# A change to a kernel

A Trainium2 kernel in raw Bass. Each change is traced through the code before it is run; then its result is given, and at the end why.

## The inputs

From the reference program:

~~~python
kernel_name = 'mk_seq_postln_d2_jaxref_r8_f1d74d'
~~~

The reference program's inputs, by name, type and shape:

~~~text
L0_attn_hidden_states: float32 [2, 2048, 128]
L0_attn_conv_w: float32 [128, 4]
L0_attn_Wq: float32 [128, 64]
L0_attn_Wk: float32 [128, 64]
L0_attn_Wv: float32 [128, 128]
L0_attn_Wb: float32 [128, 4]
L0_attn_Wg: float32 [128, 128]
L0_attn_norm_w: float32 [32]
L0_attn_Wo: float32 [128, 128]
L0_ffn_gate_w: float32 [128, 8]
L0_ffn_w1: float32 [8, 128, 512]
L0_ffn_b1: float32 [8, 512]
L0_ffn_w2: float32 [8, 512, 128]
L0_ffn_b2: float32 [8, 128]
L1_attn_wq_w: float32 [128, 128]
L1_attn_wq_b: float32 [128]
L1_attn_wk_w: float32 [128, 128]
L1_attn_wk_b: float32 [128]
L1_attn_wv_w: float32 [128, 128]
L1_attn_wv_b: float32 [128]
L1_attn_wo_w: float32 [128, 128]
L1_attn_wo_b: float32 [128]
L1_ffn_Wr: float32 [128, 8]
L1_ffn_br: float32 [8]
L1_ffn_W1: float32 [8, 128, 256]
L1_ffn_W3: float32 [8, 128, 256]
L1_ffn_W2: float32 [8, 256, 128]
~~~

## The kernel

This version passes the check below. Parts that the changes do not touch are left out, as marked.

~~~python
from contextlib import ExitStack
import concourse.bass as bass
from concourse import mybir
F32 = mybir.dt.float32
U32 = mybir.dt.uint32
I32 = mybir.dt.int32
ALU = mybir.AluOpType
ACT = mybir.ActivationFunctionType
AX = mybir.AxisListType
P = 128
B, L, D = 2, 2048, 128
BLOCKS = B * L // P
PER = BLOCKS // B
H, DK, DV = 4, 16, 32
QK = H * DK
CH = 32
SUB = 16
NC = P // CH
KC = 3
WID = 2 * QK + 2 * D + H
RW = DV + DK
# ... lines 22 to 29 left out
def give_back(nc, but=()):
    with nc.Block() as block:
        @block.gpsimd
        def _(pool):
            nc.clear_and_free_semaphores([s for s in TAKEN if all(s is not b for b in but)])
    TAKEN[:] = but
def run_steps(eng, steps, step):
    step(0, True, False)
    with eng.Fori(1, steps - 1) as t:
        step(t, False, False)
    step(steps - 1, False, True)
TW = RW + CH
GROUPS = B * PER // 4
QKW = 2 * QK
MAGIC = 1597463007.0
def blocks_of(g):
    n = (g % B) * PER + 4 * (g // B)
    return slice(n, n + 4)
def steps_of(t, g):
    return t[:, 4 * (g // B):4 * (g // B) + 4, g % B]
def span_of(g):
    at = (g % B) * L + (g // B) * 512
    return slice(at, at + 512)
NEWTON = 12
def newton(pool, y, t, x, done, base):
    for i in range(0, NEWTON, 4):
        if i:
            pool.wait_ge(done, base + i)
        pool.tensor_tensor(t, y, y, ALU.mult).then_inc(done, 1)
        pool.wait_ge(done, base + i + 1)
        pool.tensor_tensor(t, t, x, ALU.mult).then_inc(done, 1)
        pool.wait_ge(done, base + i + 2)
        pool.tensor_scalar(t, t, -0.5, 1.5, ALU.mult, ALU.add).then_inc(done, 1)
        pool.wait_ge(done, base + i + 3)
        pool.tensor_tensor(y, y, t, ALU.mult).then_inc(done, 1)
def stage_project(nc, io, sb):
    with ExitStack() as st:
        def tmp(name, shp):
            return st.enter_context(nc.sbuf_tensor(name, shp, F32))
        def sem(name):
            return take(nc, name)
        def bank(name, shp):
            return st.enter_context(nc.psum_tensor(name, shp, F32))
        x, vk, kq, kqT, gk, gateT, mb, ident = (sb[n] for n in ("r", "vk", "kq", "kqT", "gk", "gateT", "mb", "ident"))
        mask_s, eye, ones_h = sb["mask_s"], sb["eye"], sb["ones_h"]
        xT = tmp("xT", [D, B, KC + L])
        conv, hT = [tmp(f"conv{i}", [D, 512]) for i in range(2)], [tmp(f"hT{i}", [D, 512]) for i in range(2)]
        wall, cw = tmp("wall", [D, WID]), tmp("cw", [D, KC + 1])
        sq = tmp("sq", [P, 4, QKW])
        n2, rn, nt = (tmp(n, [P, 4 * 2 * H]) for n in ("n2", "rn", "nt"))
        kqr = [tmp(f"kqr{i}", [P, 4, QKW]) for i in range(2)]
        kqn = [tmp(f"kqn{i}", [P, 4, 2, H, CH]) for i in range(2)]
        th, beta = tmp("th", [P, 4, H]), tmp("beta", [P, 4, H])
        ga, gb = tmp("ga", [P, 4, H, SUB]), tmp("gb", [P, 4, H, SUB])
        a16 = [tmp(f"a16_{i}", [P, 4, H, SUB]) for i in range(2)]
        cau4, sub8, cau = tmp("cau4", [P, NC, CH]), tmp("sub8", [P, NC, 2]), tmp("cau", [P, CH])
        psX, psV, psG, psE = bank("psX", [P, 4, P]), bank("psV", [P, 4, D]), bank("psG", [P, 512]), bank("psE", [P, 2, 2, P])
# ... lines 87 to 97 stand in the diff
        def kq_of(g):
            return psP[:, :, 0:2 * (QKW + H)].rearrange("p a (j c) -> p a j c", j=2)
        with nc.Block() as block:
            @block.sync
            def _(sp):
                for g in range(2):
                    sp.dma_start(x[:, blocks_of(g)], x_dram[:, g % B, g // B]).then_inc(x_in[g], 16)
                sp.dma_start(cw[:, :], io["L0_conv_w"][:, :]).then_inc(cw_in, 16)
                for n, c in (("L0_Wk", 0), ("L0_Wq", QK), ("L0_Wb", QKW), ("L0_Wv", QKW + H), ("L0_Wg", QKW + H + D)):
                    sp.dma_start(wall[:, c:c + io[n].shape[1]], io[n][:, :]).then_inc(w_in, 16)
                for g in range(2, GROUPS):
                    sp.dma_start(x[:, blocks_of(g)], x_dram[:, g % B, g // B]).then_inc(x_in[g], 16)
                for g in range(GROUPS):
                    sp.wait_ge(a_done, g + 1)
                    sp.dma_start(a_dram[:, blocks_of(g)], a16[g % 2][:, :, :, :].rearrange("p n h c -> p n (h c)")).then_inc(stored[g % 2], 16)
                for i in range(2):
                    sp.wait_ge(stored[i], 16 * GROUPS // 2)
            @block.gpsimd
            def _(pool):
                made = 0
                def keep_where(ap, base, pattern, mult, op=ALU.is_ge, fill=0.0):
                    nonlocal made
                    pool.wait_ge(const, made)
                    pool.affine_select(out=ap, in_=ap, compare_op=op, fill=fill, base=base, pattern=pattern,
                                       channel_multiplier=mult).then_inc(const, 1)
                    made += 1
                pool.memset(ident[:, :], 0.0).then_inc(const, 1)
                pool.memset(cau4[:, :, :], 1.0).then_inc(const, 1)
                pool.memset(sub8[:, :, :], 1.0).then_inc(const, 1)
                pool.memset(ones_h[:, :], 1.0 / DV).then_inc(const, 1)
                pool.memset(xT[:, :, 0:KC], 0.0).then_inc(const, 1)
                for i in range(2):
                    pool.memset(kqn[i][:, :, :, :, :], 0.0).then_inc(const, 1)
                made = 7
                keep_where(ident[:, :], 0, [[-1, P]], 1, ALU.not_equal, 1.0)
                keep_where(cau4[:, :, :], 0, [[-CH, NC], [0, CH]], 1)
                keep_where(cau4[:, :, :], 0, [[CH, NC], [1, CH]], -1)
                keep_where(sub8[:, :, :], 0, [[-CH, NC], [-SUB, 2]], 1)
                keep_where(sub8[:, :, :], SUB - 1, [[CH, NC], [SUB, 2]], -1)
                keep_where(ones_h[:, :], 0, [[-DV, H]], 1)
                keep_where(ones_h[:, :], DV - 1, [[DV, H]], -1)
                def scale_rows(g):
                    s = blocks_of(g)
                    pool.wait_ge(g_sb, 2 * g + 2)
                    pool.tensor_tensor(ga[:, :, :, :], steps_of(gk, g)[:, :, :, 0:SUB], spread(mb[:, s, :, 0], SUB), ALU.mult).then_inc(a_step, 1)
                    pool.tensor_tensor(gb[:, :, :, :], steps_of(gk, g)[:, :, :, SUB:CH], spread(mb[:, s, :, 1], SUB), ALU.mult).then_inc(a_step, 1)
                    if g >= 2:
                        pool.wait_ge(stored[g % 2], 16 * (g // 2))
                    pool.wait_ge(a_step, 2 * g + 2)
                    pool.tensor_tensor(a16[g % 2][:, :, :, :], ga[:, :, :, :], gb[:, :, :, :], ALU.add).then_inc(a_done, 1)
                    pool.wait_ge(a_done, g + 1)
                for g in range(GROUPS + 2):
                    if g < GROUPS:
# ... lines 151 to 158 stand in the diff
                                           spread(beta[:, :, :].rearrange("p n h -> p (n h)"), 2),
                                           mask_s[:, :].unsqueeze(1).broadcast_to([P, 4 * H, 2]), ALU.mult).then_inc(b_step, 1)
                        pool.wait_ge(b_step, 2 * g + 2)
                    if 1 <= g <= GROUPS:
                        pool.wait_ge(normed, g)
                        pool.tensor_copy(steps_of(vk, g - 1)[:, :, :, DV:RW], kqn[(g - 1) % 2][:, :, 0, :, 0:DK]).then_inc(k_copied, 1)
                    if g >= 2:
                        scale_rows(g - 2)
            @block.tensor
            def _(pe):
                def x_up(g):
                    pe.wait_ge(x_in[g], 16)
                    if g:
                        pe.wait_ge(xT_sb, g)
                    for k in range(4):
                        mm = nc.tensor.transpose(psX[:, k], x[:, blocks_of(g)][:, k], ident[:, :])
                    mm.then_inc(xT_ps, 1)
                def project(g):
                    pe.wait_ge(h_done, g + 1)
                    if g:
                        pe.wait_ge(raw, g)
                        pe.wait_ge(tanhed, g)
                        pe.wait_ge(v_done, g)
                    h = hT[g % 2]
                    for k in range(4):
                        c = (k % 2) * (QKW + H)
                        nc.tensor.matmul(psP[:, k // 2, c:c + QKW + H], h[:, k * P:(k + 1) * P], wall[:, 0:QKW + H],
                                         start=True, stop=True)
                        mm = nc.tensor.matmul(psV[:, k], h[:, k * P:(k + 1) * P], wall[:, QKW + H:QKW + H + D],
                                              start=True, stop=True)
                    mm.then_inc(proj, 1)
                    if g:
                        pe.wait_ge(gate_done, g)
                    nc.tensor.matmul(psG[:, :], wall[:, QKW + H + D:WID], h[:, :], start=True, stop=True).then_inc(gate_ps, 1)
                def kq_up(g, half):
                    pe.wait_ge(normed, g + 1)
                    if 2 * g + half:
                        pe.wait_ge(kq_sb, 2 * g + half)
                    for k in range(2):
                        for a in range(2):
                            mm = nc.tensor.transpose(psE[:, k, a], kqn[g % 2][:, 2 * half + k, a].rearrange("p h c -> p (h c)"), ident[:, :])
                    mm.then_inc(kq_ps, 1)
                def scores(g, pair):
                    pe.wait_ge(kq_sb, 2 * g + 2)
                    if 2 * g + pair:
                        pe.wait_ge(g_sb, 2 * g + pair)
                        pe.wait_ge(m_sb, 2 * g + pair)
                    for k in range(4):
                        n = blocks_of(g).start + k
                        for c in range(NC):
                            for i in range(2):
                                rows = slice((2 * pair + i) * CH, (2 * pair + i) * CH + DK)
                                mm = nc.tensor.matmul(psF[c * CH:(c + 1) * CH, i, k * 2 * CH:(k + 1) * 2 * CH],
                                                      kqT[rows, n, 0, c * CH:(c + 1) * CH], kqT[rows, n, :, c * CH:(c + 1) * CH],
                                                      start=True, stop=True)
                    mm.then_inc(f_ps, 1)
                pe.wait_ge(const, 14)
                x_up(0)
                x_up(1)
                pe.wait_ge(w_in, 16 * 5)
                for g in range(GROUPS + 2):
                    if g + 2 < GROUPS:
                        x_up(g + 2)
                    if g < GROUPS:
                        project(g)
                    if 1 <= g <= GROUPS:
                        kq_up(g - 1, 0)
                    if g >= 2:
                        scores(g - 2, 0)
                    if 1 <= g <= GROUPS:
                        kq_up(g - 1, 1)
                    if g >= 2:
                        scores(g - 2, 1)
            @block.scalar
            def _(act):
                def copy_x(g):
                    act.wait_ge(xT_ps, g + 1)
                    act.activation(xT[:, g % B, KC + 512 * (g // B):KC + 512 * (g // B + 1)], psX[:, :, :].rearrange("p k l -> p (k l)"),
                                   ACT.Copy).then_inc(xT_sb, 1)
                def copy_kq(g, half):
                    act.wait_ge(kq_ps, 2 * g + half + 1)
                    n = blocks_of(g).start + 2 * half
                    act.activation(kqT[:, n:n + 2], psE[:, :, :, :], ACT.Copy).then_inc(kq_sb, 1)
                def copy_scores(g, pair):
# ... lines 243 to 252 stand in the diff
                            act.wait_ge(gate_ps, g - 1)
                        act.activation(hT[g % 2][:, :], conv[g % 2][:, :], ACT.Silu).then_inc(h_done, 1)
                    if g + 2 < GROUPS:
                        copy_x(g + 2)
                    if g < GROUPS:
                        act.wait_ge(proj, g + 1)
                        if g:
                            act.wait_ge(sums, g)
                        act.activation(sq[:, :, :].rearrange("p (a j) c -> p a j c", a=2), kq_of(g)[:, :, :, 0:QKW], ACT.Square).then_inc(squared, 1)
                        if g >= 2:
                            act.wait_ge(normed, g - 1)
                        act.activation(kqr[g % 2][:, :, :].rearrange("p (a j) c -> p a j c", a=2), kq_of(g)[:, :, :, 0:QKW], ACT.Copy).then_inc(raw, 1)
                        if g:
                            act.wait_ge(b_step, 2 * g - 1)
                        act.activation(th[:, :, :].rearrange("p (a j) h -> p a j h", a=2), kq_of(g)[:, :, :, QKW:QKW + H], ACT.Tanh, scale=0.5).then_inc(tanhed, 1)
                        act.activation(steps_of(vk, g)[:, :, :, 0:DV], psV[:, :, :].rearrange("p n (h c) -> p n h c", h=H), ACT.Copy).then_inc(v_done, 1)
                        act.wait_ge(gate_ps, g + 1)
# ... lines 270 to 276 stand in the diff
                    if 1 <= g <= GROUPS:
                        copy_kq(g - 1, 1)
                    if g >= 2:
                        copy_scores(g - 2, 1)
            @block.vector
# ... lines 282 to 293 stand in the diff
                    dve.wait_ge(squared, g + 1)
                    nc.vector.tensor_reduce(n2[:, :], sq[:, :, :].rearrange("p n (h c) -> p (n h) c", c=DK), AX.X, ALU.add).then_inc(sums, 1)
                    dve.wait_ge(sums, g + 1)
# ... lines 297 to 307 stand in the diff
                        .then_inc(normed, 1)
                def mask_scores(g, pair):
                    dve.wait_ge(g_sb, 2 * g + pair + 1)
                    for i in range(2):
                        ins = nc.vector.tensor_tensor(steps_of(kq, g)[:, :, 2 * pair + i, DK:RW], psF[:, i, 0:4 * 2 * CH].rearrange("p (k a l) -> p k a l", k=4, a=2)[:, :, 1],
                                                      cau[:, :].unsqueeze(1).broadcast_to([P, 4, CH]), ALU.mult)
                    ins.then_inc(m_sb, 1)
                dve.wait_ge(const, 14)
                nc.vector.tensor_reduce(cau[:, :], cau4[:, :, :].rearrange("p c l -> p l c"), AX.X, ALU.add).then_inc(masks, 1)
                nc.vector.tensor_reduce(mask_s[:, :], sub8[:, :, :].rearrange("p c l -> p l c"), AX.X, ALU.add).then_inc(masks, 1)
                nc.vector.tensor_reduce(eye[:, :], ident[:, :].rearrange("p (c l) -> p l c", c=NC), AX.X, ALU.add).then_inc(masks, 1)
                dve.wait_ge(masks, 3)
                dve.wait_ge(cw_in, 16)
                convolve(0)
                for g in range(GROUPS + 2):
                    if 1 <= g <= GROUPS:
# ... lines 324 to 333 stand in the diff
def stage_invert(nc, io, sb):
    SU = CH // SUB
    with ExitStack() as st:
        def tmp(name, shp):
            return st.enter_context(nc.sbuf_tensor(name, shp, F32))
        def sem(name):
            return take(nc, name)
        w_raw, of_head, tri2 = tmp("l_w_raw", [D, 4, D]), tmp("l_of_head", [P, NH]), tmp("l_tri2", [P, 2, LC])
        l_in, l_const, l_masks, l_ps = sem("l_in"), sem("l_const"), sem("l_masks"), sem("l_ps")
        psW = st.enter_context(nc.psum_tensor("l_psW", [P, 4, P], F32))
        wT, b_q, b_k, b_v, b_o, tri, of_j, of_jd, b_qj, S = (sb["l_" + n] for n in (
            "wT", "b_q", "b_k", "b_v", "b_o", "tri", "of_j", "of_jd", "b_qj", "S"))
        A, T, TT = tmp("i_A", [P, SU, SUB, H, SUB]), tmp("i_T", [P, SU, H, SUB, SUB]), tmp("i_TT", [P, SU, SUB, H, SUB])
        A2 = tmp("i_A2", [P, SU, H, SUB, SUB])
        prod = tmp("i_prod", [P, SU * H * 64])
        a_turned = sem("a_turned")
        a_in, t_set, step, turned, stored, back = (sem(n) for n in ("a_in", "t_set", "i_step", "turned", "i_stored", "i_back"))
        a_view, t_view = (t[:, :, :, :, :].rearrange("p s h i j -> p (s h) i j") for t in (A2, T))
        by_head = [A[:, s].rearrange("p i h j -> p h i j") for s in range(SU)]
        with nc.Block() as block:
            @block.sync
            def _(sp):
                sp.dma_start(A[:, :, :, :, :].rearrange("p s i h j -> p (s i h j)"), io["a_dram"].rearrange("(p i) c -> p (i c)", i=CH)).then_inc(a_in, 16)
                for i, n in enumerate(("wq", "wk", "wv", "wo")):
                    sp.dma_start(w_raw[:, i], io[f"L1_{n}_w"][:, :]).then_inc(l_in, 16)
                sp.dma_start(b_q[:, :], io["L1_wq_b"].rearrange("(n a) -> n a", a=1)).then_inc(l_in, 16)
                sp.dma_start(b_k[:, :], io["L1_wk_b"].rearrange("(n a) -> n a", a=1)).then_inc(l_in, 16)
                sp.dma_start(b_v[:, :], io["L1_wv_b"].rearrange("(a e) -> a e", a=1).broadcast_to([P, D])).then_inc(l_in, 16)
                sp.dma_start(b_o[:, :], io["L1_wo_b"].rearrange("(a e) -> a e", a=1).broadcast_to([P, D])).then_inc(l_in, 16)
                t_out = io["t_dram"].rearrange("(p s j) c -> p s (j c)", s=SU, j=SUB)
                sp.wait_ge(turned, SU)
                sp.dma_start(t_out, TT[:, :, :, :, :].rearrange("p s j h i -> p s (j h i)")).then_inc(stored, 16)
                sp.wait_ge(stored, 16)
                sp.dma_start(sb["tinv"][:, :, :], io["t_dram"].rearrange("(n p) c -> p n c", p=P)).then_inc(back, 16)
                sp.wait_ge(back, 16)
                sp.wait_ge(l_in, 16 * 8)
            @block.gpsimd
            def _(pool):
                pool.memset(T[:, :, :, :, :], 0.0).then_inc(t_set, 1)
                pool.wait_ge(t_set, 1)
                pool.memset(T[:, :, :, :, :].rearrange("p s h i j -> p (s h) (i j)")[:, :, 0:SUB * SUB:SUB + 1], 1.0).then_inc(t_set, 1)
                pool.memset(tri2[:, :, :], 1.0).then_inc(l_const, 1)
                pool.memset(of_head[:, :], 1.0).then_inc(l_const, 1)
                for ap, base, pattern, mult, at in ((tri2[:, :, :], 0, [[-LC, 2], [0, LC]], 1, 2), (of_head[:, :], 0, [[-DH, NH]], 1, 2),
                                                    (tri2[:, :, :], 0, [[LC, 2], [1, LC]], -1, 3), (of_head[:, :], DH - 1, [[DH, NH]], -1, 4)):
                    pool.wait_ge(l_const, at)
                    pool.affine_select(out=ap, in_=ap, compare_op=ALU.is_ge, fill=0.0, base=base, pattern=pattern,
                                       channel_multiplier=mult).then_inc(l_const, 1)
                pool.memset(S[:, :, 1, 3, 1], 0.0)
            @block.tensor
            def _(pe):
                pe.wait_ge(l_in, 16 * 8)
                for i in range(4):
                    mm = nc.tensor.transpose(psW[:, i], w_raw[:, i], sb["ident"][:, :])
                mm.then_inc(l_ps, 1)
            @block.scalar
            def _(act):
                act.wait_ge(a_in, 16)
                act.activation(A2[:, 0], by_head[0], ACT.Copy).then_inc(a_turned, 1)
                act.wait_ge(l_ps, 1)
                act.activation(wT[:, :, :].rearrange("p a d -> p (a d)"), psW[:, :, :].rearrange("p a d -> p (a d)"), ACT.Copy)
                act.wait_ge(step, 2 * (SUB - 1))
                act.activation(TT[:, 0], T[:, 0].rearrange("p h i j -> p j h i"), ACT.Copy).then_inc(turned, 1)
# ... lines 397 to 421 left out
def stage_delta(nc, io, sb):
    with ExitStack() as st:
        def tmp(name, shp):
            return st.enter_context(nc.sbuf_tensor(name, shp, F32))
        def sem(name):
            return take(nc, name)
        def bank(name, shp):
            return st.enter_context(nc.psum_tensor(name, shp, F32))
        vk, kq, kqT, gk, mb, tinv, oT = (sb[n] for n in ("vk", "kq", "kqT", "gk", "mb", "tinv", "oT"))
# ... lines 431 to 436 left out
        S = tmp("S", [P, NC, B, DV])
        psY, psZ = bank("d_psY", [P, B * H, RW]), bank("d_psZ", [P, B * H, RW])
        psC, psS, psO = bank("d_psC", [P, NC, 512]), bank("d_psS", [P, B, DV]), bank("d_psO", [P, B, P])
        vk_in, kq_in, gk_in, y_ps, y_sb, z_ps, z_sb, w_ps, uw_done, c_ps, on_done, mt_done, qe_done, s_ps, s_sb, o_ps, o_done, const = (
            sem(n) for n in ("vk_in", "kq_in", "gk_in", "y_ps", "y_sb", "z_ps", "z_sb", "w_ps", "uw_done", "c_ps", "on_done",
                             "mt_done", "qe_done", "s_ps", "s_sb", "o_ps", "o_done", "d_const"))
        passed = sem("passed")
        expanded = [sem(f"expanded{i}") for i in range(2)]
        def row(c):
            return slice(c * CH, (c + 1) * CH)
        def key(c):
            return slice(c * CH, c * CH + DK)
        def wide(t):
            return t[:, 0:B * H * RW].rearrange("p (h c) -> p h c", c=RW)
        with nc.Block() as block:
            @block.sync
            def _(sp):
                for t in range(PER):
# ... lines 455 to 462 left out
                    sp.dma_start(kq_now[:, :, :].rearrange("p h c -> p (h c)"), kq[:, t].rearrange("p b h c -> p (b h c)")).then_inc(kq_in, 16)
                sp.wait_ge(kq_in, 16 * PER)
            @block.gpsimd
            def _(pool):
                pool.memset(S[:, 0], 0.0).then_inc(const, 1)
                pool.memset(mt[:, :, :, :], 0.0).then_inc(const, 1)
                pool.memset(uw[:, :], 0.0).then_inc(const, 1)
# ... lines 470 to 479 left out
            def _(pe):
# ... lines 481 to 506 left out
                def per_chunk(t, start):
# ... lines 508 to 514 left out
                    for b in range(B):
                        for h in range(H):
# ... lines 517 to 520 left out
                            for c in range(NC):
                                nc.tensor.matmul(psC[row(h), c, b * P + RW + CH:b * P + RW + 2 * CH], uw[row(c), at:at + DV], kq_now[row(c), bh, DK:RW],
# ... lines 523 to 544 left out
                pe.wait_ge(const, 3)
# ... lines 546 to 561 left out
            def _(act):
                for t in range(PER):
# ... lines 564 to 566 left out
                    act.activation(wide(y0), psY[:, :, :], ACT.Copy).then_inc(y_sb, 1)
                    act.wait_ge(z_ps, t + 1)
                    act.activation(wide(zz), psZ[:, :, :], ACT.Copy, scale=mask_s[:, 1:2]).then_inc(z_sb, 1)
# ... lines 570 to 573 left out
                    act.activation(on[t % 2][:, :, :, :], psC[:, :, 0:B * P].rearrange("p c (b l) -> p c b l", b=B)[:, :, :, RW:RW + 2 * CH], ACT.Copy)\
                        .then_inc(on_done, 1)
            @block.vector
            def _(dve):
# ... lines 578 to 589 left out
                dve.wait_ge(const, 3)
                dve.sem_inc(s_sb, 1)
                dve.sem_inc(o_done, 1)
                for t in range(PER + 1):
# ... lines 594 to 606 left out
                    if t < PER:
# ... lines 608 to 611 left out
                        nc.vector.tensor_tensor(mt[:, :, :, 0:DK], eye[:, 0:DK].unsqueeze(1).unsqueeze(1).broadcast_to([P, NC, B, DK]),
                                                c_out[:, :, :, 0:DK], ALU.subtract).then_inc(mt_done, 1)
                        q = kqT[:, t:t + PER + 1:PER, 1].rearrange("p b (c l) -> p c b l", c=NC)
                        nc.vector.tensor_tensor(qe[:, :, :, :].rearrange("p b c l -> p c b l"), q, c_out[:, :, :, DK:RW], ALU.subtract)\
                            .then_inc(qe_done, 1)
def stage_close_delta(nc, io, sb, w, v, router, w_in, v_in, router_in):
    with ExitStack() as st:
        def tmp(name, shp):
            return st.enter_context(nc.sbuf_tensor(name, shp, F32))
        def sem(name):
            return take(nc, name)
# ... lines 623 to 628 left out
        ms, rs, nt = (tmp(f"c_{n}", [P, BLOCKS, H]) for n in ("ms", "rs", "nt"))
        psM = [bank(f"c_psM{i}", [P, 4, H]) for i in range(2)]
        psB, psO = [bank(f"c_psB{i}", [P, 512]) for i in range(2)], [bank(f"c_psO{i}", [P, 4, D]) for i in range(2)]
        o_in, router_set, squared, m_ps, m_sb, guess, root, spread_ps, gated, scaled, o_ps, r_done, wn_done = (sem(f"c_{n}") for n in (
            "o_in", "router_set", "squared", "m_ps", "m_sb", "guess", "root", "spread_ps", "gated", "scaled", "o_ps", "r_done", "wn_done"))
        widened = sem("c_widened")
# ... lines 635 to 637 left out
        with nc.Block() as block:
# ... lines 639 to 655 left out
            def _(act):
                def widen(g):
                    act.wait_ge(root, NEWTON * g + NEWTON)
                    if g >= 2:
                        act.wait_ge(spread_ps, g - 1)
                    act.activation(wide[g % 2][:, :, :, :], spread(rs[:, blocks_of(g), :], DV), ACT.Copy).then_inc(widened, 1)
                for g in range(GROUPS):
# ... lines 663 to 667 left out
                widen(GROUPS - 1)
            @block.gpsimd
            def _(pool):
# ... lines 671 to 678 left out
                for g in range(GROUPS):
                    s = blocks_of(g)
                    pool.wait_ge(guess, g + 1)
                    flat = lambda t: t[:, s, :].rearrange("p n h -> p (n h)")
                    newton(pool, flat(rs), flat(nt), flat(ms), root, NEWTON * g)
                    if g + 1 < GROUPS:
                        gate(g + 1)
            @block.tensor
            def _(pe):
# ... lines 688 to 711 left out
                for g in range(GROUPS + 1):
                    if g + 1 < GROUPS:
                        squares(g + 1)
                    if g < GROUPS:
# ... lines 716 to 719 left out
            def _(dve):
                def mean(g):
# ... lines 722 to 725 left out
                    nc.vector.tensor_scalar(rs[:, s].bitcast(I32), ms[:, s].bitcast(I32), -0.5, MAGIC, ALU.mult, ALU.add).then_inc(guess, 1)
                def scale(g):
# ... lines 728 to 739 left out
                for g in range(GROUPS + 1):
                    if g + 1 < GROUPS:
                        mean(g + 1)
                    if g < GROUPS:
                        scale(g)
# ... lines 745 to 748 left out
def stage_norm(nc, io, sb, tag, router=None, router_in=None, routed=None, pending=()):
    ways, outs = routed if routed is not None else (0, None)
    with ExitStack() as st:
        def tmp(name, shp):
            return st.enter_context(nc.sbuf_tensor(f"{tag}_{name}", shp, F32))
        def sem(name):
            return take(nc, f"{tag}_{name}")
        def sems(name):
            return [sem(f"{name}{b}") for b in range(B)]
        r, x, xT, ident = sb["r"], sb["x"], sb.get("xT"), sb["ident"]
# ... lines 759 to 774 left out
        with nc.Block() as block:
# ... lines 776 to 835 left out
            def _(act):
                def step(t, first, last):
# ... lines 838 to 842 left out
                    if router is not None:
                        for b in range(B):
                            act.wait_ge(t_ps[b], t + 1)
                            act.activation(xs[b][:, :, :].rearrange("p k l -> p (k l)"), psT[b][:, :], ACT.Copy).then_inc(t_sb[b], 1)
                            if xT is not None:
                                act.activation(xT[:, bass.ds(512 * t + b * L, 512)], psT[b][:, :], ACT.Copy).then_inc(t_out[b], 1)
                        for b in range(B):
                            act.activation(x[:, group(t, b)], xn[b][:, :, :], ACT.Copy).then_inc(copied[b], 1)
# ... lines 851 to 875 left out
            else:
# ... lines 877 to 881 left out
                def _(pe):
                    if router_in is not None:
                        pe.wait_ge(router_in, 32)
                    def step(t, first, last):
                        for b in range(B):
                            if not first:
                                pe.wait_ge(t_out[b] if xT is not None else t_sb[b], t)
# ... lines 889 to 906 left out
def newton_dve(dve, y, t, x, done, base):
    for i in range(0, 9, 3):
        if i:
            dve.wait_ge(done, base + i)
        dve.tensor_tensor(t, y, y, ALU.mult).then_inc(done, 1)
        dve.wait_ge(done, base + i + 1)
        dve.scalar_tensor_tensor(t, t, -0.5, x, ALU.mult, ALU.mult).then_inc(done, 1)
        dve.wait_ge(done, base + i + 2)
        dve.scalar_tensor_tensor(y, t, 1.5, y, ALU.add, ALU.mult).then_inc(done, 1)
    dve.wait_ge(done, base + 9)
TILES = (B * L + E * (P - 1)) // P
def stage_single(nc, io, sb, tag, w_in, wa, wb, b2):
# ... lines 919 to 925 left out
    with ExitStack() as st:
        def tmp(name, shp, dt=F32):
            return st.enter_context(nc.sbuf_tensor(f"{tag}_{name}", shp, dt))
        def sem(name):
            return take(nc, f"{tag}_{name}")
# ... lines 931 to 936 left out
        before, ones = tmp("before", [P, P], F16), tmp("ones", [P, P], F16)
# ... lines 938 to 949 left out
        xT = [tmp(f"xT{i}", [D, P]) for i in range(2)]
# ... lines 951 to 955 left out
        ve, rs, nt = (tmp(n, [P, TILES]) for n in ("ve", "rs", "nt"))
# ... lines 957 to 959 left out
        const, step, exped, weighed, selected, counted, upto_done, placed, hot, found, decoded, numbered, packed, read, stored = (sem(n) for n in (
            "const", "step", "exped", "weighed", "selected", "counted", "upto_done", "placed", "hot", "found", "decoded", "numbered", "packed",
            "read", "stored"))
        b1_in, b1_ps, b1_done, y_done, rooted = (sem(n) for n in ("b1_in", "b1_ps", "b1_done", "y_done", "rooted"))
        up_in = [sem(f"up_in{i}") for i in range(WDEEP)]
        row_in = [sem(f"row_in{i}") for i in range(ROWS)]
        x_ps, x_sb, h_ps, h_done, y_ps, z_done, root, n_done, sent = (sem(n) for n in (
            "x_ps", "x_sb", "h_ps", "h_done", "y_ps", "z_done", "root", "n_done", "sent"))
# ... lines 968 to 977 left out
        with nc.Block() as block:
            @block.sync
            def _(sp):
                sp.dma_start(b1_rows[:, :], io["L0_ffn_b1"].rearrange("e (f p) -> (e f) p", p=P)).then_inc(b1_in, 16)
                sp.wait_ge(weighed, 1)
                sp.wait_ge(const, 2)
# ... lines 984 to 999 left out
            def _(pool):
# ... lines 1001 to 1010 left out
                pool.memset(pack[:, :], 0.0).then_inc(const, 1)
                pool.wait_ge(const, 1)
                pool.affine_select(out=before[:, :], in_=before[:, :], compare_op=ALU.is_ge, fill=0.0, base=-1, pattern=[[1, P]],
                                   channel_multiplier=-1)
                pool.affine_select(out=tri[:, :], in_=tri[:, :], compare_op=ALU.is_ge, fill=0.0, base=-1, pattern=[[1, BLOCKS + 1]],
                                   channel_multiplier=-1).then_inc(const, 1)
                for j in range(PACK):
                    pool.wait_ge(const, 2 + j)
                    pool.affine_select(out=pack[:, :], in_=pack[:, :], compare_op=ALU.not_equal, fill=float(E ** j), base=-j,
                                       pattern=[[-PACK, WORDS]], channel_multiplier=1).then_inc(const, 1)
# ... lines 1021 to 1037 left out
            def _(pe):
                pe.wait_ge(b1_in, 16)
                nc.tensor.transpose(psY[0][:, 0:E * NF], b1_rows[:, :], ident[0:E * NF, 0:E * NF]).then_inc(b1_ps, 1)
                pe.wait_ge(const, 2 + PACK)
# ... lines 1042 to 1061 left out
                def up(g):
                    pe.wait_ge(x_sb, g + 1)
                    pe.wait_ge(up_in[g % WDEEP], 16 * (g // WDEEP) + 16)
                    if g >= 3:
                        pe.wait_ge(h_done, NF * (g - 2))
                    for f in range(NF):
                        mm = nc.tensor.matmul(psH[g % 3][:, f], up_w[g % WDEEP][:, f * P:(f + 1) * P], xT[g % 2][:, :], start=True, stop=True)
                    mm.then_inc(h_ps, 1)
                def down(g, who):
                    pe.wait_ge(h_done, NF * g + NF)
# ... lines 1072 to 1090 left out
            def _(act):
# ... lines 1092 to 1094 left out
                act.activation(b1[:, :], psY[0][:, 0:E * NF], ACT.Copy).then_inc(b1_done, 1)
                def copy_x(g):
# ... lines 1097 to 1099 left out
                    act.activation(xT[g % 2][:, :], psX[:, 0:P], ACT.Copy).then_inc(x_sb, 1)
                def gelu(g):
# ... lines 1102 to 1105 left out
                    for f in range(NF):
                        act.activation(hT[g % DEEP][:, f], psH[g % 3][:, f], ACT.Gelu, bias=b1[:, bass.ds(who * NF + f, 1)]).then_inc(h_done, 1)
# ... lines 1108 to 1116 left out
            def _(dve):
# ... lines 1118 to 1124 left out
                dve.wait_ge(const, 2 + PACK)
# ... lines 1126 to 1171 left out
                def roots(m):
# ... lines 1173 to 1175 left out
                    newton_dve(v, rs[:, s], nt[:, s], ve[:, s], root, 9 * m)
# ... lines 1177 to 1183 left out
def stage_attend(nc, io, sb, router, br_in):
    C, R = LC, 4
    NJ = NH // R
    UNITS = 2 * R
    G = GROUPS
    with ExitStack() as st:
        def tmp(name, shp):
            return st.enter_context(nc.sbuf_tensor(f"l_{name}", shp, F32))
        def sem(name):
            return take(nc, f"l_{name}")
# ... lines 1194 to 1196 left out
        wT, b_q, b_k, b_v, b_o, tri, of_j, of_jd, b_qj, vw, S = (sb["l_" + n] for n in (
            "wT", "b_q", "b_k", "b_v", "b_o", "tri", "of_j", "of_jd", "b_qj", "vw", "S"))
        xT, xs, z, oT = tmp("xT", [D, 4, P]), tmp("xs", [D, 4, P]), tmp("z", [P, 4, D]), tmp("oT", [D, 4, 2, C])
# ... lines 1200 to 1211 left out
        row_in = [sem(f"row_in{g}") for g in range(G)]
        x_ps, x_sb, xb_done, q_ps, k_ps, k_sb, kt_ps, kt_sb, v_ps, v_sb = (sem(n) for n in (
            "x_ps", "x_sb", "xb_done", "q_ps", "k_ps", "k_sb", "kt_ps", "kt_sb", "v_ps", "v_sb"))
        a_ps, a_sb, d_ps, d_sb, s_sb, q_half, o_ps, o_sb, y_ps, z_done, stat, var, rooted, inv, shifted, xn_done, t_ps, t_sb, l_ps, l_sb = (sem(n) for n in (
# ... lines 1216 to 1230 left out
        with nc.Block() as block:
# ... lines 1232 to 1252 left out
            def _(pe):
# ... lines 1254 to 1260 left out
                def queries(g):
                    pe.wait_ge(x_sb, g + 1)
                    nc.tensor.matmul(flat(psR[0][:, :, :]), wT[:, 0], flat(xT[:, :, :]), start=True, stop=True).then_inc(q_ps, 1)
                def keys(g):
                    pe.wait_ge(q_half, g + 1)
                    nc.tensor.matmul(flat(psR[0][:, :, :]), wT[:, 1], flat(xT[:, :, :]), start=True, stop=True).then_inc(k_ps, 1)
# ... lines 1267 to 1275 left out
                def values(g):
                    pe.wait_ge(k_sb, g + 1)
                    for k in range(4):
                        mm = nc.tensor.matmul(psR[0][:, k], xT[:, k], wT[:, 2], start=True, stop=True)
# ... lines 1280 to 1381 left out
            def _(act):
                def copy_x(g):
                    act.wait_ge(x_ps, g + 1)
                    act.activation(flat(xT[:, :, :]), flat(psR[0][:, :, :]), ACT.Copy).then_inc(x_sb, 1)
                def copy_q(g):
# ... lines 1387 to 1392 left out
                    for j in range(NJ):
                        ins = act.activation(qm[g % 2][:, :, j], psR[0][:, :, :].rearrange("p k (c l) -> p (k c) l", l=C), ACT.Identity,
                                             scale=of_j[:, j:j + 1], bias=b_qj[:, j:j + 1])
# ... lines 1396 to 1399 left out
                def copy_kt(g):
                    act.wait_ge(kt_ps, g + 1)
                    act.activation(flat(kt[g % 2][:, :, :]), flat(psR[1][:, :, :]), ACT.Copy).then_inc(kt_sb, 1)
                def copy_out(g):
                    act.wait_ge(o_ps, 2 * g + 2)
                    act.activation(oT[:, :, :, :].rearrange("p k c l -> p c k l"), psO[:, :, 0:4 * C].rearrange("p c (k l) -> p c k l", k=4),
                                   ACT.Copy).then_inc(o_sb, 1)
                def root(g):
                    act.wait_ge(var, g + 1)
                    act.activation(sd[:, :], ve[:, :], ACT.Sqrt).then_inc(rooted, 1)
                def normalise(g):
                    act.wait_ge(shifted, g + 1)
                    act.wait_ge(xb_done, g + 1)
                    for k in range(4):
                        act.activation(xe[:, blocks_of(g).start + k, 0:D], z[:, k], ACT.Identity, scale=rstd[:, k:k + 1], bias=shift[:, k:k + 1]).then_inc(xn_done, 1)
                def copy_normed(g):
                    act.wait_ge(t_ps, g + 1)
                    act.activation(flat(xs[:, :, :]), flat(psR[1][:, :, :]), ACT.Copy).then_inc(t_sb, 1)
# ... lines 1418 to 1421 left out
                for g in range(G + 2):
# ... lines 1423 to 1435 left out
                    if 1 <= g <= G:
                        root(g - 1)
            @block.vector
            def _(dve):
                v = nc.vector
                def mask_scores(g, pair):
                    n = R * (2 * g + pair)
                    if g:
                        dve.wait_ge(o_ps, 2 * g + pair - 1)
                    for r in range(R):
                        dve.wait_ge(a_ps, n + r + 1)
                        v.tensor_tensor(A[pair][:, r].rearrange("p k j l -> p (k j) l"), psA[r][:, :, :].rearrange("p k (j l) -> p (k j) l", l=C),
                                        tri[:, :].unsqueeze(1).broadcast_to([P, 2 * NJ, C]), ALU.mult).then_inc(a_sb, 1)
# ... lines 1449 to 1492 left out
                for g in range(G + 2):
# ... lines 1494 to 1496 left out
                    if now:
                        mask_scores(g, 0)
                        keep_deltas(g)
                        add_states(g)
                        mask_scores(g, 1)
# ... lines 1502 to 1509 left out
def stage_chain(nc, io, sb, tag, v_in, br_in, wac, wb):
# ... lines 1511 to 1519 left out
    with ExitStack() as st:
        def tmp(name, shp, dt=F32):
            return st.enter_context(nc.sbuf_tensor(f"{tag}_{name}", shp, dt))
        def sem(name):
            return take(nc, f"{tag}_{name}")
        def sems(name, n=2):
            return [sem(f"{name}{i}") for i in range(n)]
# ... lines 1527 to 1539 left out
        before, ones = tmp("before", [P, P], F16), tmp("ones", [P, P], F16)
# ... lines 1541 to 1554 left out
        xT = sb["spare"][:, 0:B * L].rearrange("p (t l) -> p t l", l=P)
# ... lines 1556 to 1562 left out
        const, step, exped, owned, recip, g_step, weighed, stored = (sem(n) for n in (
            "const", "step", "exped", "owned", "recip", "g_step", "weighed", "stored"))
        selected, counted, upto_done, placed, split, hot, hot_col, found, decoded, present, based, numbered, worded, read = (sem(n) for n in (
            "selected", "counted", "upto_done", "placed", "split", "hot", "hot_col", "found", "decoded", "present", "based", "numbered", "worded", "read"))
        row_in, up_in = sems("row_in", ODD), sems("up_in", WDEEP)
        x_ps, x_sb, h_ps, silu, h_done, y_ps, z_done, var, rooted, shifted, n_done, sent = (sem(n) for n in (
            "x_ps", "x_sb", "h_ps", "silu", "h_done", "y_ps", "z_done", "var", "rooted", "shifted", "n_done", "sent"))
# ... lines 1570 to 1587 left out
        with nc.Block() as block:
# ... lines 1589 to 1603 left out
            def _(pool):
                pool.iota(rank[:, :], pattern=[[-1, E]], base=E, channel_multiplier=0, allow_small_or_imprecise_dtypes=True)
                at = 0
                pool.memset(holds[:, :, :], 0.0).then_inc(const, 1)
# ... lines 1608 to 1624 left out
                pool.iota(tile_hi[:, :], pattern=[[0, 1]], base=P, channel_multiplier=P, allow_small_or_imprecise_dtypes=True).then_inc(const, 1)
                pool.wait_ge(const, 2)
                pool.affine_select(out=before[:, :], in_=before[:, :], compare_op=ALU.is_ge, fill=0.0, base=-1, pattern=[[1, P]],
                                   channel_multiplier=-1)
                pool.affine_select(out=tri[:, :], in_=tri[:, :], compare_op=ALU.is_ge, fill=0.0, base=-1, pattern=[[1, BLOCKS + 1]],
                                   channel_multiplier=-1).then_inc(const, 1)
# ... lines 1631 to 1638 left out
                pool.memset(nth[:, :], 0.0).then_inc(const, 1)
# ... lines 1640 to 1658 left out
                def root(t):
# ... lines 1660 to 1672 left out
                for t in range(BLOCKS + 1):
# ... lines 1674 to 1676 left out
                    if t < BLOCKS:
                        root(t)
# ... lines 1679 to 1682 left out
            def _(pe):
# ... lines 1684 to 1688 left out
                def up(i, t):
                    pe.wait_ge(x_sb, min(i // 2, BLOCKS - 1) + 1)
                    pe.wait_ge(up_in[i % WDEEP], 16 * (i // WDEEP) + 16)
                    if i >= 3:
                        pe.wait_ge(h_done, i - 2)
                    for f in range(UPS):
                        mm = nc.tensor.matmul(psH[i % 3][:, f], up_w[i % WDEEP][:, f * P:(f + 1) * P],
                                              xT[:, bass.ds(t, 1)].rearrange("p a l -> p (a l)"), start=True, stop=True)
                    mm.then_inc(h_ps, 1)
                def down(i, at):
                    e = (at + E - 1) & (E - 1)
                    pe.wait_ge(h_done, i + 1)
# ... lines 1701 to 1706 left out
                pe.wait_ge(const, 4)
# ... lines 1708 to 1747 left out
            def _(act):
                def copy_x(t):
                    act.wait_ge(x_ps, t + 1)
                    act.activation(xT[:, t], psX[:, 0:P], ACT.Copy).then_inc(x_sb, 1)
                def gate(i):
                    act.wait_ge(h_ps, i + 1)
                    if i >= 2:
                        act.wait_ge(h_done, i - 1)
                    act.activation(pre[i % 2][:, :, :], psH[i % 3][:, 0:NF], ACT.Silu).then_inc(silu, 1)
                def normalise(t):
                    act.wait_ge(shifted, t + 1)
                    act.activation(row[:, t, 0:D], row[:, t, 0:D], ACT.Identity, scale=rs[:, t:t + 1], bias=shift[:, t:t + 1]).then_inc(n_done, 1)
# ... lines 1760 to 1772 left out
            def _(dve):
# ... lines 1774 to 1789 left out
                dve.wait_ge(const, 1)
# ... lines 1791 to 1799 left out
                dve.wait_ge(const, 4)
# ... lines 1801 to 1843 left out
                def multiply(i):
# ... lines 1845 to 1847 left out
                    v.tensor_tensor(hT[i % DEEP][:, :, :], pre[i % 2][:, :, :], psH[i % 3][:, NF:2 * NF], ALU.mult).then_inc(h_done, 1)
# ... lines 1849 to 1871 left out
def build(nc, io):
# ... lines 1873 to 1875 left out
    with ExitStack() as ctx:
# ... lines 1877 to 1886 left out
        with ExitStack() as steps:
            def step(name, shp):
                return steps.enter_context(nc.sbuf_tensor(name, shp, F32))
            sb["vk"], sb["kq"], sb["gk"] = step("vk", [P, PER, B, H, RW]), step("kq", [P, PER, B, H, RW]), step("gk", [P, PER, B, H, CH])
# ... lines 1891 to 1905 left out
        sb["slot"] = ctx.enter_context(nc.sbuf_tensor("slot", [P, BLOCKS], U32))
        stage_norm(nc, io, sb, "n0", router[0], router_in=router_in)
        with ExitStack() as att:
            sb["l_vw"] = [att.enter_context(nc.sbuf_tensor(f"l_vw{i}", [P, 4, NH + 1, 4 * DH], F32)) for i in range(2)]
# ... lines 1910 to 1930 left out
~~~

## The check

Each version is built for the chip and then run in the instruction-level simulator with its race detector on. The run must end, and the outputs must be finite and agree with the reference within bounds. A version can fail by a data race, a semaphore race, a deadlock, NaN or inf, wrong values, a read of memory that it has not written, or a refusal by the build. The simulator fills memory that was never written with NaN and refuses most reads of bytes that still belong to an earlier tile. The race detector takes semaphore waits and drains, with what follows from them, as order. Queue order serves between TensorE's matmuls and transposes, except in the row-tile case below; on another engine it does not order a compute instruction's write after an earlier compute instruction's read, whatever the distance. It also counts as data races, when nothing orders them, two engines on one PSUM bank and 32-partition quadrant, reads included; two matmuls from different row tiles of one tiling mode into one bank and quadrant; and two Pool instructions in which different Q7 cores both read or both write the same 16 partitions, the cores being counted from each operand's start partition. A wait on an engine's compute instruction covers its earlier compute instructions. Most reads of SBUF or PSUM bytes last written under another tensor's name are refused, padding included.

## Change 1, to the kernel above

~~~diff
--- before.py
+++ after.py
@@ -87,11 +87,11 @@
         psP, psF = bank("psP", [P, 2, 512]), bank("psF", [P, 2, 512])
         x_in, w_in, cw_in = [sem(f"x_in{g}") for g in range(GROUPS)], sem("w_in"), sem("cw_in")
         const, masks = sem("p_const"), sem("p_masks")
-        xT_ps, xT_sb, taps, conv_done, h_done = (sem(n) for n in ("xT_ps", "xT_sb", "taps", "conv_done", "h_done"))
+        xT_ps, xT_sb, taps, tapped, conv_done, h_done = (sem(n) for n in ("xT_ps", "xT_sb", "taps", "tapped", "conv_done", "h_done"))
         proj, gate_ps, gate_done, squared, tanhed, v_done = (sem(n) for n in ("proj", "gate_ps", "gate_done", "squared", "tanhed", "v_done"))
         sums, guess, root, normed, n_step = (sem(n) for n in ("sums", "guess", "root", "normed", "n_step"))
         raw, kq_ps, kq_sb, f_ps, g_sb, m_sb = (sem(n) for n in ("raw", "kq_ps", "kq_sb", "f_ps", "g_sb", "m_sb"))
-        b_step, a_step, a_done, k_copied = (sem(n) for n in ("b_step", "a_step", "a_done", "k_copied"))
+        b_step, a_step, a_done, k_copied, k_kept = (sem(n) for n in ("b_step", "a_step", "a_done", "k_copied", "k_kept"))
         stored = [sem(f"p_stored{i}") for i in range(2)]
         x_dram = io["x"].rearrange("b (t k p) d -> p b t k d", p=P, k=4)
         a_dram = io["a_dram"].rearrange("(n p) c -> p n c", p=P)
@@ -151,8 +151,6 @@
                         s = blocks_of(g)
                         pool.wait_ge(tanhed, g + 1)
                         pool.tensor_scalar(beta[:, :, :], th[:, :, :], 0.5, 0.5, ALU.mult, ALU.add).then_inc(b_step, 1)
-                        pool.wait_ge(guess, g + 1)
-                        newton(pool, rn[:, :], nt[:, :], n2[:, :], root, NEWTON * g)
                         pool.wait_ge(masks, 3)
                         pool.wait_ge(b_step, 2 * g + 1)
                         pool.tensor_tensor(mb[:, s, :, :].rearrange("p n h s -> p (n h) s"),
@@ -243,10 +241,20 @@
                     act.wait_ge(f_ps, 2 * g + pair + 1)
                     act.activation(steps_of(gk, g)[:, :, 2 * pair:2 * pair + 2], psF[:, :, 0:4 * 2 * CH].rearrange("p i (k a l) -> p k i a l", k=4, a=2)[:, :, :, 0],
                                    ACT.Copy).then_inc(g_sb, 1)
+                def tap(g):
+                    act.wait_ge(xT_sb, g + 1)
+                    act.activation(conv[g % 2][:, :], xT[:, g % B, 512 * (g // B):512 * (g // B) + 512], ACT.Copy, scale=cw[:, 0:1]).then_inc(tapped, 1)
                 copy_x(0)
                 copy_x(1)
+                act.wait_ge(const, 14)
+                act.wait_ge(cw_in, 16)
+                tap(0)
                 for g in range(GROUPS + 2):
                     s = blocks_of(g)
+                    if g + 1 < GROUPS:
+                        if g:
+                            act.wait_ge(h_done, g)
+                        tap(g + 1)
                     if g < GROUPS:
                         act.wait_ge(conv_done, g + 1)
                         if g >= 2:
@@ -270,7 +278,7 @@
                         act.activation(gateT[:, span_of(g)], psG[:, :], ACT.Silu).then_inc(gate_done, 1)
                     if 1 <= g <= GROUPS:
                         act.wait_ge(normed, g)
-                        act.activation(steps_of(kq, g - 1)[:, :, :, 0:DK], kqn[(g - 1) % 2][:, :, 0, :, 0:DK], ACT.Copy).then_inc(k_copied, 1)
+                        act.activation(steps_of(kq, g - 1)[:, :, :, 0:DK], kqn[(g - 1) % 2][:, :, 0, :, 0:DK], ACT.Copy).then_inc(k_kept, 1)
                         copy_kq(g - 1, 0)
                     if g >= 2:
                         copy_scores(g - 2, 0)
@@ -282,12 +290,11 @@
             def _(dve):
                 def convolve(g):
                     out, b, at = conv[g % 2][:, :], g % B, 512 * (g // B)
-                    dve.wait_ge(xT_sb, g + 1)
-                    if g >= 2:
-                        dve.wait_ge(h_done, g - 1)
-                    nc.vector.tensor_scalar(out, xT[:, b, at:at + 512], cw[:, 0:1], None, ALU.mult).then_inc(taps, 1)
                     for i in range(1, KC + 1):
-                        dve.wait_ge(taps, KC * g + i)
+                        if i == 1:
+                            dve.wait_ge(tapped, g + 1)
+                        else:
+                            dve.wait_ge(taps, (KC - 1) * g + i - 1)
                         nc.vector.scalar_tensor_tensor(out, xT[:, b, at + i:at + i + 512], cw[:, i:i + 1], out, ALU.mult, ALU.add)\
                             .then_inc(taps if i < KC else conv_done, 1)
                 def normalise(g):
@@ -297,11 +304,13 @@
                     nc.vector.tensor_scalar(n2[:, :], n2[:, :], 1e-24, None, ALU.max).then_inc(n_step, 1)
                     dve.wait_ge(n_step, g + 1)
                     nc.vector.tensor_scalar(rn[:, :].bitcast(I32), n2[:, :].bitcast(I32), -0.5, MAGIC, ALU.mult, ALU.add).then_inc(guess, 1)
+                    dve.wait_ge(guess, g + 1)
+                    newton_dve(nc.vector, rn[:, :], nt[:, :], n2[:, :], root, 9 * g)
                 def scale_kq(g):
-                    dve.wait_ge(root, NEWTON * g + NEWTON)
                     if g >= 2:
                         dve.wait_ge(kq_ps, 2 * g - 2)
-                        dve.wait_ge(k_copied, 2 * g - 2)
+                        dve.wait_ge(k_copied, g - 1)
+                        dve.wait_ge(k_kept, g - 1)
                     dve.wait_ge(raw, g + 1)
                     nc.vector.tensor_tensor(kqn[g % 2][:, :, :, :, 0:DK].rearrange("p n a h c -> p (n a h) c"),
                                             kqr[g % 2][:, :, :].rearrange("p n (h c) -> p (n h) c", c=DK), spread(rn[:, :], DK), ALU.mult)\
@@ -324,10 +333,11 @@
                         scale_kq(g - 1)
                     if g + 1 < GROUPS:
                         convolve(g + 1)
+                    if g >= 2:
+                        mask_scores(g - 2, 0)
                     if g < GROUPS:
                         normalise(g)
                     if g >= 2:
-                        mask_scores(g - 2, 0)
                         mask_scores(g - 2, 1)
 NH, LC = 16, 64
 DH = D // NH
~~~

### Trace

1. Hunks, in order.
   - (a) Two new semaphores, `tapped` and `k_kept`.
   - (b) Pool loses `pool.wait_ge(guess, g + 1)` and its `newton` call on `rn`, `nt`, `n2`, `root`.
   - (c) The scalar engine gains `tap(g)`, which writes `conv[g % 2]` from `xT` scaled by `cw[:, 0:1]`. It waits on `const`, `cw_in`, `xT_sb` and `h_done`.
   - (d) The scalar copy of K into `kq` increments `k_kept` in place of `k_copied`.
   - (e) `convolve` loses tap 0 with its `xT_sb` and `h_done` waits. It waits on `tapped`, and `taps` is recounted.
   - (f) `normalise` waits on `guess` and calls `newton_dve` with base `9 * g`.
   - (g) `scale_kq` drops the `root` wait and splits the `k_copied` wait.
   - (h) `mask_scores(g - 2, 0)` moves ahead of `normalise(g)`.

2. Hunk (a). `take` supplies two more names to this stage. The printed stage holds 8 `x_in` entries and some forty others, against the 256 on the core, of which some are reserved. Nothing else in it uses either name.

3. Hunk (b): which waits left Pool? `guess` ordered `n2` and `rn` before Newton, and the Newton waits ordered Newton's own steps. Remaining Pool work at g:
   - `beta` reads `th` after `tanhed` reaches g+1.
   - The `mb` product reads `beta` after `b_step` 2g+1 and `mask_s` after `masks` 3.
   - Next trip's `beta` write must follow that product's read, and `pool.wait_ge(b_step, 2 * g + 2)` stands at the end.
   - `kqn` is copied after `normed` g.
   - In `scale_rows`, `ga` and `gb` are rewritten after `a_done` of the previous trip.

   None of these depended on `guess` or `root`.

4. Hunk (c), operands. `activation(..., ACT.Copy, scale=cw[:, 0:1])` reads SBUF, writes SBUF and takes a [128,1] pointer scale. The Trainium skill's ScalarE page allows per-partition pointer operands for scale, and the kernel has the same form with `scale=mask_s[:, 1:2]`. The read is `xT[:, b, 512t : 512t+512]`, 512 columns inside KC+2048.

5. Who writes those columns before the read? `copy_x(g)` fills from 3+512t. Columns 512t to 512t+2 come from `copy_x(g-2)`, or for t=0 from Pool's memset. The memset is behind `act.wait_ge(const, 14)`, the copies are behind `xT_sb` g+1 (counted on one engine, covering earlier copies), and `cw` is behind `cw_in` 16. All bytes are written under the name `xT`.

6. Can the `xT_sb` wait be reached? Before the loop `copy_x(0)` and `copy_x(1)` are issued, then `tap(0)` needs 1. At g=0 `tap(1)` needs 2, and two are issued. At g=3 `tap(4)` needs 5, and copies 0 to 4 were issued by trip 2. At g=6 `tap(7)` needs 8, and `copy_x(7)` was issued in trip 5. At g=7 the guard stops it.

7. Is `conv` overwritten while in use? `tap(g+1)` writes `conv[(g+1) % 2]`, last read by the Silu of g-1, whose increment brings `h_done` to g. The code waits `h_done` ≥ g for g ≥ 1. For g=0 it is `conv[1]`'s first use. The vector engine's writes of group g-1 lie before that Silu through `conv_done`. So both older accesses are ordered, not merely queued.

8. Hunk (e). At i=1 the vector engine waits `tapped` ≥ g+1, which follows `tap(g)`. That in turn follows `xT_sb` ≥ g+1 and `h_done` ≥ g-1 on the scalar engine, so both removed waits are implied. The shifted reads reach column 512t+514, the last column written by `copy_x(g)`. Counts: i=1 and i=2 increment `taps`, two per group. At g=0, i=2 waits 1 and i=3 waits 2. At g=3 they wait 7 and 8. At g=7 they wait 15 and 16. `(KC - 1) * g + i - 1` gives exactly these.

9. Hunk (d) with (g). Formerly `k_copied` took two engines' increments and its wait was 2g-2. Now Pool alone gives `k_copied` and the scalar engine alone `k_kept`, one per group. `scale_kq(g)` rewrites `kqn[g % 2]`, read for g-2, and needs g-1 of each. At g=2 both waits are 1, at g=7 both are 6. The transposes' reads are covered by `kq_ps` 2g-2. No other printed wait names `k_copied`.

10. Hunk (f). `newton_dve(dve, y, t, x, done, base)` is called with `rn`, `nt`, `n2`, each [128,32] fp32 at partition 0. The definition stands later in the module, but it is looked up when the stage runs. Each trip computes t=y², then t=-0.5·t·x, then y=(t+1.5)·y, three trips as on Pool (12/4). Nine increments per group match `9 * g`, and the steps wait base+1, +2, +3 and so on to +9. `root` has only this incrementer now. Pool's share is gone, so no foreign increment can meet a wait.

11. Same-engine hazards: off TensorE, queue order is not enough for a write after a read.
    - `n2` is rewritten at g+1 after Newton's read, closed by the final wait at base+9.
    - `nt` is closed by the same wait.
    - `rn` is rewritten in `normalise(g)` after `scale_kq(g-1)` read it. Is there an order, at g=1 especially, with no `mask_scores` between? The `sums` g+1 wait is on a later vector instruction and so covers `scale_kq(g-1)`.
    - The seed is read by Newton only after `guess` g+1.
    - `scale_kq` reads `rn` after base+9, so dropping its `root` wait loses nothing.

12. Hunk (h): can the earlier mask block? In trip g it needs `g_sb` 2g-3, the scalar engine's `copy_scores(g-2, 0)` in its trip g. That lies behind:
    - `conv_done` g+1 (vector trip g-1) and `proj`;
    - `sums` g (vector trip g-1) and `b_step` 2g-1 (Pool trip g-1);
    - `normed` g (`scale_kq(g-1)`, earlier in vector trip g);
    - TensorE `scores(g-2, 0)`, which needs `m_sb` 2g-4, from trip g-1.

    None needs `normalise(g)`. The second mask needs `scores(g-2, 1)`, hence `m_sb` 2g-3, given by the first.

13. Does `tap` close a cycle? Vector trip g waits `tapped` g+2 from scalar trip g, so scalar trip g-1 must end. That trip's last `copy_scores(g-3, 1)` needs `mask_scores(g-3, 0)`, in vector trip g-1. `h_done` g is also from scalar trip g-1. At g=0, scalar `tap(1)` comes before the `conv_done` 1 wait. In trips 8 and 9 no tap or convolve remains. No cycle appears.

14. PSUM with the moved mask. `psF` is read by the vector engine after `g_sb`, and TensorE rewrites it only after both `g_sb` and `m_sb`. The next scalar read follows that rewrite through `f_ps`, so no two engines share a bank at once. The mask writes `kq` columns DK:RW, disjoint from the scalar copy's 0:DK.

15. Weighing. Arithmetic is unchanged apart from rounding order in Newton. The riskiest new access is the scalar write of `conv[(g + 1) % 2]`, closed by `act.wait_ge(h_done, g)`. Next is the same-engine reuse of `rn`, closed by the `sums` wait. No fault was found on any schedule, so a pass is forecast.

Verdict before the run: it passes the check (chance of passing: 91 in 100).

### Result

The version passed the check. It also gave the right result on a Trainium2 chip.

## Why change 1 passed

A near version failed with a data race:

~~~text
RaceCondition: Single-core race (core 0)
WRITE(kqn0) without proper synchronization with prior op READ(kqn0) which is Pool instruction #24, but this WRITE is only synchronized with Pool instructions through #22.
Prior Instruction I-122 :  PL TensorCopy wait:S[normed]>=1 out=[dt.float32@vk_set+32:[[6144, 128], [384, 4], [48, 4], [1, 16]]] in=[dt.float32@kqn0_set:[[1024, 128], [256, 4], [32, 4], [1, 16]]]  update:S[k_copied]++1
Current Instruction I-1379 : DVE TensorTensor wait:S[raw]>=3 out=[dt.float32@kqn0_set:[[1024, 128], [32, 32], [1, 16]]] in=[dt.float32@kqr0_set:[[512, 128], [1, 512]], dt.float32@rn_set:[[32, 128], [1, 32], [0, 16]]] op=AluOpType.mult  update:S[normed]++1
~~~

From that version to this one:

~~~diff
--- before.py
+++ after.py
@@ -92,5 +92,5 @@
         sums, guess, root, normed, n_step = (sem(n) for n in ("sums", "guess", "root", "normed", "n_step"))
         raw, kq_ps, kq_sb, f_ps, g_sb, m_sb = (sem(n) for n in ("raw", "kq_ps", "kq_sb", "f_ps", "g_sb", "m_sb"))
-        b_step, a_step, a_done, k_copied = (sem(n) for n in ("b_step", "a_step", "a_done", "k_copied"))
+        b_step, a_step, a_done, k_copied, k_kept = (sem(n) for n in ("b_step", "a_step", "a_done", "k_copied", "k_kept"))
         stored = [sem(f"p_stored{i}") for i in range(2)]
         x_dram = io["x"].rearrange("b (t k p) d -> p b t k d", p=P, k=4)
@@ -279,5 +279,5 @@
                     if 1 <= g <= GROUPS:
                         act.wait_ge(normed, g)
-                        act.activation(steps_of(kq, g - 1)[:, :, :, 0:DK], kqn[(g - 1) % 2][:, :, 0, :, 0:DK], ACT.Copy).then_inc(k_copied, 1)
+                        act.activation(steps_of(kq, g - 1)[:, :, :, 0:DK], kqn[(g - 1) % 2][:, :, 0, :, 0:DK], ACT.Copy).then_inc(k_kept, 1)
                         copy_kq(g - 1, 0)
                     if g >= 2:
@@ -310,5 +310,6 @@
                     if g >= 2:
                         dve.wait_ge(kq_ps, 2 * g - 2)
-                        dve.wait_ge(k_copied, 2 * g - 2)
+                        dve.wait_ge(k_copied, g - 1)
+                        dve.wait_ge(k_kept, g - 1)
                     dve.wait_ge(raw, g + 1)
                     nc.vector.tensor_tensor(kqn[g % 2][:, :, :, :, 0:DK].rearrange("p n a h c -> p (n a h) c"),
~~~

The riskiest place is `scale_kq(2)` rewriting `kqn[0]` while Pool's copy of group 0's K may still be reading it. In the starting kernel one semaphore, `k_copied`, took increments from both Pool and the scalar engine, with the wait at `2 * g - 2`. That total does not say whose copies are done.

What protected it there was `dve.wait_ge(root, NEWTON * g + NEWTON)`. For g=2 this needed 36, the last step of Pool's `newton` in trip 2, issued after Pool's trip 1 copy. By the check's rule, a wait on an engine's compute instruction covers its earlier compute instructions.

The change moves Newton to the vector engine and removes that cover. In the near version the scalar engine's copies for groups 0 and 1 can bring `k_copied` to 2 alone. The message names exactly this pair: I-1379 writes `kqn0`, ordered with Pool only through #22, while I-122 is Pool's #24.

This version lets Pool alone increment `k_copied`, with the wait at `g - 1`, so the first Pool copy must be finished at g=2. The scalar copy was already covered: `raw` ≥ 3 comes from scalar trip 2, after that copy in trip 1. The repair therefore rests on the Pool count; a version without the `k_kept` wait was not run. The deciding rule comes from the check's text and the message.

The trace in hindsight. The forecast was right. Step 9 decided it: one incrementer per semaphore, both waits 1 at g=2 and 6 at g=7.

Step 11 is false in "dropping its `root` wait loses nothing": that wait also ordered Pool's `kqn` copy before the rewrite, and only the split `k_copied` restores this.

Step 2 is false in "some forty others": apart from the 8 `x_in` entries the stage takes 34, so 42 in all.

Step 15 ranks `conv` and `rn` as riskiest and passes over `kqn`, where the near version failed.

The pass settles the deadlock doubts of steps 12 and 13 and the same-engine order of step 11, in the simulator. The version was also right on the chip.

To carry over. When work moves off an engine, list the other accesses of that engine which the removed wait also ordered. Then check whether any remaining wait on a semaphore that two engines increment can be met by one of them alone.
